# A change to a kernel

A Trainium2 kernel in Tile. Each change is traced through the code before it is run; then its result is given, and at the end why.

## The inputs

From the reference program:

~~~python
kernel_name = 'mk_xattn_seq_d1_seqx_r4_28c815'
~~~

The reference program's inputs, by name, type and shape:

~~~text
x: float32 [128, 128, 256]
ctx_1024: float32 [128, 128, 256]
L0_xattn_Wq: float32 [256, 256]
L0_xattn_bq: float32 [256]
L0_xattn_Wk: float32 [256, 256]
L0_xattn_bk: float32 [256]
L0_xattn_Wv: float32 [256, 256]
L0_xattn_bv: float32 [256]
L0_xattn_Wo: float32 [256, 256]
L0_xattn_bo: float32 [256]
L0_xattn_ln1_g: float32 [256]
L0_xattn_ln1_b: float32 [256]
L0_xattn_W1: float32 [256, 1024]
L0_xattn_b1: float32 [1024]
L0_xattn_W2: float32 [1024, 256]
L0_xattn_b2: float32 [256]
L0_xattn_ln2_g: float32 [256]
L0_xattn_ln2_b: float32 [256]
~~~

## The kernel

This version passes the check below. Parts that the changes do not touch are left out, as marked.

~~~python
import collections
from contextlib import ExitStack
import concourse.bass as bass
import concourse.tile as tile
from concourse import mybir
from concourse.masks import make_identity
from concourse._compat import with_exitstack
F32 = mybir.dt.float32
AF = mybir.ActivationFunctionType
ALU = mybir.AluOpType
AX = mybir.AxisListType
P = 128
# ... lines 13 to 37 left out
):
    nc = tc.nc
    B, S, D = x.shape
    assert S == P
    DFF = W1.shape[1]
    H = 16
    DK = D // H
    KC = D // P
    FC = DFF // P
    TP = 2 * P
    NS = P // 32
    HH = H // 2
    NP = B // 2
    HP = P // 2
# ... lines 52 to 56 left out
    const = ctx.enter_context(tc.tile_pool(name="const", bufs=1))
    loads = ctx.enter_context(tc.tile_pool(name="loads", bufs=3))
    proj = ctx.enter_context(tc.tile_pool(name="proj", bufs=2))
    soft = ctx.enter_context(tc.tile_pool(name="soft", bufs=1))
    ffn = ctx.enter_context(tc.tile_pool(name="ffn", bufs=2))
    small = ctx.enter_context(tc.tile_pool(name="small", bufs=2))
    dram = ctx.enter_context(
        tc.tile_pool(name="dram", bufs=2, space=bass.MemoryType.DRAM)
    )
    psum = ctx.enter_context(tc.tile_pool(name="psum", bufs=1, space=bass.MemoryType.PSUM))
    states = {}
# ... lines 68 to 102 left out
    def row(v, name, at=None):
# ... lines 104 to 176 left out
    cxT = const.tile([P, KC, 2, P], F32, tag="cxT", name="cxT")
# ... lines 178 to 180 left out
        return psum.tile([P, 512], F32, tag=f"b{i}", name=name)
    def empty(n):
        for _ in range(n):
# ... lines 184 to 197 left out
    def transposed(src, name):
        pt = bank(name)
        for k in range(KC):
            for s in range(2):
                at = (2 * k + s) * P
# ... lines 203 to 206 left out
    def out_across(src, name, queue):
        n = src.shape[2]
        mid = dram.tile([NS, NS, 32, n], F32, tag=name[: name.index("_")], name=name)
# ... lines 210 to 217 left out
        st = states.setdefault(p, {})
# ... lines 219 to 223 left out
        st = states[p]
# ... lines 225 to 239 left out
        st = states[p]
# ... lines 241 to 250 left out
    def combine_wq():
        nc.gpsimd.tensor_tensor(dq, bqs_c[:, 1:2], bqs_c[:, 0:1], ALU.subtract)
        a = lambda m, k: wq[:, k, m * P : (m + 1) * P]
        nc.gpsimd.tensor_tensor(wqs[:, 0], a(1, 0), a(1, 1), ALU.add)
        nc.gpsimd.tensor_tensor(wqs[:, 1], wqs[:, 0], a(0, 0), ALU.subtract)
        nc.gpsimd.tensor_tensor(wqs[:, 2], a(0, 0), a(1, 0), ALU.subtract)
        nc.gpsimd.tensor_tensor(wqs[:, 3], a(0, 1), wqs[:, 1], ALU.subtract)
    def combine_x(p, part):
        st = states[p]
        blocks = st["xT"].rearrange("p k (s t) -> p (k s) t", s=2)
# ... lines 261 to 269 left out
    class Query:
        AT = {2: (0, 0), 6: (0, 1), 1: (0, 2), 4: (1, 0), 5: (1, 1), 7: (1, 2), 3: (1, 1)}
        def __init__(self, p, banks=(4, 7)):
            st = states[p]
            self.p, self.b, self.qs = p, st["xT"], st["qS"]
            self.qT = st["qT"] = proj.tile([P, KC, TP], F32, tag="qT", name=f"qT_{p}")
            self.where, self.ps = banks, {}
        def run(self, *which):
            a = lambda m, k: wq[:, k, m * P : (m + 1) * P]
            b = lambda k, s: self.b[:, k, s * P : (s + 1) * P]
            for w in which:
# ... lines 281 to 287 left out
                if u not in self.ps:
                    self.ps[u] = at_bank(self.where[u], f"pq_{self.p}_{u}")
                nc.tensor.matmul(
                    self.at(w), left, right, start=w in (2, 4), stop=True, skip_group_check=True,
                )
        def at(self, w, n=1):
            u, v = self.AT[w]
            return self.ps[u][:, v * P : (v + n) * P]
        def keep(self):
            self.u1 = self.qT[:, 1, :P]
            nc.scalar.activation(
                self.u1, self.at(1), AF.Identity, bias=bqs_c[:, 0:1], scale=1.0
            )
        def first(self):
            nc.vector.tensor_tensor(
                self.qT[:, 0].rearrange("p (s t) -> p s t", s=2),
                self.at(2, 2).rearrange("p (s t) -> p s t", s=2),
                self.u1[:, None, :].to_broadcast([P, 2, P]), ALU.add,
            )
        def u3_(self):
            self.u3 = self.qs[:, 2]
            nc.vector.scalar_tensor_tensor(
                self.u3, self.at(7), dq, self.qT[:, 0, P:], ALU.add, ALU.add
            )
        def second(self):
            nc.vector.tensor_tensor(
                self.qT[:, 1].rearrange("p (s t) -> p s t", s=2),
                self.at(4, 2).rearrange("p (s t) -> p s t", s=2),
                self.u3[:, None, :].to_broadcast([P, 2, P]), ALU.add,
            )
        def third(self):
            nc.vector.tensor_tensor(
                self.qT[:, 0, P:], self.qT[:, 0, P:], self.at(3), ALU.add
            )
    def project_keys(p):
        st = states[p]
        st["pk"] = project(wk, st["cT"], at_bank(0, f"pk_{p}") if p > 3 else bank(f"pk_{p}"))
    def copy_keys(p, ms=range(KC), es=range(2)):
        st = states[p]
# ... lines 327 to 336 left out
        st = states[p]
# ... lines 338 to 344 left out
    def spread_values(p, parts=range(2)):
        st = states[p]
        pv = st["pv"]
        st["vz"] = vzs[p % 2]
        for s in parts:
            nc.scalar.copy(
                st["vz"][:, s, :, 0:4:3, :],
                pv[:, s * D : (s + 1) * D].rearrange("p (r e d) -> p r e d", e=2, d=DK),
            )
    def stack_values(p, parts=range(2)):
        st = states[p]
        pv = st["pv"]
        st["vd"] = vds[p % 2]
        for e in parts:
            nc.scalar.copy(
                st["vd"][e * HP : (e + 1) * HP, :, :, e, :].rearrange("p s r d -> p (s r) d"),
                pv[:HP].rearrange("p (u e d) -> p u e d", e=2, d=DK)[:, :, e, :],
            )
    SOFT = {
        "sm_0": 0, "pT_0": 2, "sm_1": 3, "pT_1": 0, "sm_2": 1, "tb_2": 2, "pT_2": 3, "sm_3": 0,
        "tb_3": 1, "pT_3": 2, "sm_4": 3, "tb_4": 0, "pT_4": 3, "sm_5": 1, "tb_5": 2, "pT_5": 3,
        "sm_6": 0, "tb_6": 1, "pT_6": 0,
# ... lines 367 to 375 stand in the diff
            st["sm"] = wide(f"sm_{p}")
        at, n = (0, P) if hi else (H * P, HP)
        return st["sm"][:, at : at + H * n].rearrange("p (h j) -> p h j", j=n)
    def maxima(p, hi):
        st = states[p]
        if ("nmx", hi) not in st:
            st["nmx", hi] = small.tile([P, H], F32, tag=f"nmx{hi}", name=f"nmx{hi}_{p}")
        return st["nmx", hi]
    def scores(p, hi):
        st = states[p]
        n = P if hi else HP
        sps = [at_bank(r, f"pss{hi}_{p}_{r}") for r in range(NS)]
        for m in range(KC):
            for s in range(2):
                first = s * P
                for r in range(NS):
                    strip = slice(32 * r, 32 * r + 32)
                    nc.tensor.matmul(
                        sps[r][
                            s * HP : (s + 1) * HP, m * 2 * n : (m + 1) * 2 * n
                        ].rearrange("p (e j) -> p e j", e=2),
                        st["qT"][strip, m, first + hi * HP : first + hi * HP + HP],
# ... lines 398 to 401 left out
    def scores_both(p):
        st = states[p]
        for hi in range(2):
            st["sps", hi] = [
                at_bank(r if hi else (6, 7, 4, 5)[r], f"pss{hi}_{p}_{r}") for r in range(NS)
            ]
            one, two = (0, 1), (2, 3)
        for strips, hi, m in (
            (two, 0, 0), (one, 1, 0), (two, 0, 1), (one, 1, 1),
            (two, 1, 0), (two, 1, 1), (one, 0, 0), (one, 0, 1),
        ):
            n = P if hi else HP
            for s in range(2):
                for r in strips:
                    strip, first = slice(32 * r, 32 * r + 32), s * P
                    nc.tensor.matmul(
                        st["sps", hi][r][
                            s * HP : (s + 1) * HP, m * 2 * n : (m + 1) * 2 * n
                        ].rearrange("p (e j) -> p e j", e=2),
                        st["qT"][strip, m, first + hi * HP : first + hi * HP + HP],
# ... lines 422 to 424 left out
    def mask(p, hi, rs):
        st = states[p]
        n = P if hi else HP
        no = neg.rearrange("p u j -> p (u j)") if hi else neg[:, 1, :]
        for r in rs:
            nc.vector.tensor_tensor(
                probabilities(p, hi)[:, 4 * r : 4 * r + 4, :],
                st["sps", hi][r][:, : 4 * n].rearrange("p (n j) -> p n j", j=n),
                no[:, None, :].to_broadcast([P, 4, n]),
# ... lines 434 to 436 left out
        st = states[p]
# ... lines 438 to 440 left out
    def less(p, hi, part):
        st = states[p]
        n = P if hi else HP
        sm, nmx = probabilities(p, hi), maxima(p, hi)
        nc.gpsimd.tensor_tensor(
            sm[:, part, :], sm[:, part, :],
            nmx[:, part, None].to_broadcast([P, part.stop - part.start, n]), ALU.add,
        )
    def exponential(p, hi, part):
        sm = probabilities(p, hi)
        nc.scalar.activation(sm[:, part, :], sm[:, part, :], AF.Exp)
    ALL, ONE, TWO = slice(0, H), slice(0, HH), slice(HH, H)
    def totals(p, hi, part):
        st = states[p]
        if ("su", hi) not in st:
            st["su", hi] = small.tile([P, H], F32, tag=f"sa{hi}", name=f"sa{hi}_{p}")
        nc.vector.tensor_reduce(st["su", hi][:, part], probabilities(p, hi)[:, part, :], AX.X, ALU.add)
        reciprocal(p, hi, part)
    def sums(p, hi, part):
        st = states[p]
        sm = probabilities(p, hi)
        n = sm.shape[2]
        rs = st.pop(("rs", hi, part.start))
        nc.gpsimd.tensor_tensor(
            sm[:, part, :], sm[:, part, :],
            rs[:, :, None].to_broadcast([P, part.stop - part.start, n]), ALU.mult,
        )
    def reciprocal(p, hi, part):
        st = states[p]
        rs = small.tile([P, H], F32, tag=f"rs{hi}", name=f"rs{hi}_{p}_{part.start}")
        rs = st["rs", hi, part.start] = rs[:, part]
        nc.vector.reciprocal(rs, st["su", hi][:, part])
    def turn(p, hi, t):
        st = states[p]
        if "tb" not in st:
            st["tb"] = wide(f"tb_{p}").rearrange("p (j n) -> p j n", j=NS)
        at = (t if hi else 2) * 256
        nc.vector.transpose(
            st["tb"][:, :, at : at + 256].rearrange("p j (n a) -> p n j a", a=32),
            probabilities(p, hi).rearrange("p h j -> p (h j)")[:, t * 1024 : (t + 1) * 1024].rearrange(
                "p (n j a) -> p n j a", j=NS, a=32
            ),
        )
    def send(p, t):
        st = states[p]
        if "pT" not in st:
            pT = st["pT whole"] = wide(f"pT_{p}").rearrange("p (i n) -> p i n", i=NS)
            st["pT"] = pT.rearrange("p i (n a) -> p i n a", a=32)
        at = slice(256 * t, 256 * t + 256)
        mid = st["through", t] = dram.tile([NS, 32, NS, 256], F32, tag=f"pTt{t}", name=f"pTt{t}_{p}", bufs=1)
        nc.sync.dma_start(mid.rearrange("i b j n -> (i b) j n"), st["tb"][:, :, at])
    def fetch(p, t):
        st = states[p]
        mid = st.pop(("through", t))
        for j in range(NS):
            nc.sync.dma_start(
                st["pT whole"][32 * j : 32 * j + 32, :, 256 * t : 256 * t + 256],
                mid[:, :, j].rearrange("i b n -> b i n"),
            )
    def bring(p, queue, which):
        st = states[p]
        if "pT" not in st:
            pT = st["pT whole"] = wide(f"pT_{p}").rearrange("p (i n) -> p i n", i=NS)
            st["pT"] = pT.rearrange("p i (n a) -> p i n a", a=32)
        for u in which:
            i, j = u // NS, u % NS
            queue.dma_start(
                st["pT whole"][32 * j : 32 * j + 32, i, :], st["tb"][32 * i : 32 * i + 32, j, :]
            )
    def turned(p, hi, t):
        st = states[p]
        sm = probabilities(p, hi).rearrange("p h j -> p (h j)")
        pt = st["pt", hi, t] = bank(f"ptp{hi}_{p}_{t}")
        for i in range(4):
            at = (4 * t + i) * P
            nc.tensor.transpose(pt[:, i * P : (i + 1) * P], sm[:, at : at + P], ident)
    def untile(p, hi, t):
        st = states[p]
        if "pT" not in st:
            pT = wide(f"pT_{p}").rearrange("p (i n) -> p i n", i=NS)
            st["pT"] = pT.rearrange("p i (n a) -> p i n a", a=32)
        n = 4 * t if hi else H + 4 * t
        nc.scalar.copy(
            st["pT"][:, :, n : n + 4, :].rearrange("p i n a -> p n i a"),
            st.pop(("pt", hi, t)).rearrange("p (n i a) -> p n i a", i=NS, a=32),
        )
    def weigh(p):
        st = states[p]
        pT = st.pop("pT")
        pc = at_bank(7, f"pc_{p}") if p > 1 else bank(f"pc_{p}")
        for m in range(KC):
            for s in range(2):
                at = (m * 2 + s) * P
                for j in range(NS):
                    nc.tensor.matmul(
                        pc[32 * j : 32 * j + 32, at : at + HP],
                        st["vd"][:, s, 4 * m + j].rearrange("p e d -> p (e d)"),
                        pT[:, 2 * s : 2 * s + 2, H + 2 * j + m, :],
                        start=True, stop=True,
                    )
            for s in range(2):
                at = (m * 2 + s) * P
                for e in range(2):
                    for j in range(NS):
                        nc.tensor.matmul(
                            pc[32 * j : 32 * j + 32, at + HP : at + P],
                            st["vz"][:, s, 4 * m + j, 2 * e : 2 * e + 2, :].rearrange(
                                "p e d -> p (e d)"
                            ),
                            pT[:, 2 * s : 2 * s + 2, 4 * j + 2 * m + e, :],
# ... lines 551 to 557 stand in the diff
        st = states[p]
        po = st["po"] = at_bank(5, f"po_{p}") if p > 1 else bank(f"po_{p}")
        for s in range(2):
            for k in range(KC):
                nc.tensor.matmul(
                    po[:, s * D : (s + 1) * D], cxT[:, k, s, :], wo[:, k, :],
                    start=(k == 0), stop=(k == KC - 1),
                )
    def stats(p, t, i):
        st = states[p]
        mv = st["mv", i] = small.tile([P, 2, 2], F32, tag=f"mv{i}", name=f"mv{i}_{p}")
        for s in range(2):
            bs = small.tile([P, 6], F32, tag="bs", name=f"bs{i}_{p}_{s}", bufs=4)
            nc.vector.bn_stats(bs, t[:, s])
            nc.vector.bn_aggr(mv[:, s], bs)
    def deviation(p, i):
        st = states[p]
        ve = small.tile([P, 2, 1], F32, tag=f"ve{i}", name=f"ve{i}_{p}")
        sd = st["sd", i] = small.tile([P, 2, 1], F32, tag=f"sd{i}", name=f"sd{i}_{p}")
        nc.gpsimd.tensor_scalar(ve, st["mv", i][:, :, 1:2], LN_EPS, None, ALU.add)
        nc.gpsimd.tensor_tensor(sd, ve, power[:, :2], ALU.pow)
    def both_stats(first, second, between=None):
        tag = f"{first[0] if first else 0}_{second[0] if second else 0}"
        mv = small.tile([P, 4, 2], F32, tag="mv", name=f"mv_{tag}")
        sd = small.tile([P, 4, 1], F32, tag="sd", name=f"sd_{tag}")
        nb = small.tile([P, 4, 1], F32, tag="nb", name=f"nb_{tag}")
        bs = small.tile([P, 4, 6], F32, tag="bsb", name=f"bsb_{tag}")
        u = 0
        for ps, i, t in ((second, 2, "t2"), (first, 1, "t1")):
            for p in ps:
                for s in range(2):
                    nc.vector.bn_stats(bs[:, u + s], states[p][t][:, s])
                for v, of in (("mv", mv), ("sd", sd), ("nb", nb)):
                    states[p][v, i] = of[:, u : u + 2]
# ... lines 592 to 601 left out
    def both_shifts(mv, sd, nb):
        n = mv.shape[1]
        deviations(mv, sd, nb)
        nc.gpsimd.tensor_tensor(nb, mv[:, :, 0:1], sd, ALU.mult)
        nc.gpsimd.tensor_tensor(nb, nb, minus[:, :n], ALU.mult)
    def attention_sum(p):
        st = states[p]
        t1 = st["t1"] = ffn.tile([P, 2, D], F32, tag="t1", name=f"t1_{p}")
        nc.vector.tensor_tensor(
            t1, st.pop("po").rearrange("p (s d) -> p s d", s=2), st.pop("xb"), ALU.add
        )
    def attention_stats(p):
        stats(p, states[p]["t1"], 1)
        deviation(p, 1)
    def norm1(p, parts=range(2)):
        st = states[p]
        x1 = st["x1"] = st["t1"]
        t1, mv, sd = x1, st["mv", 1], st["sd", 1]
        for s in parts:
            if p != 1:
                nc.scalar.activation(
                    x1[:, s], t1[:, s], AF.Identity, bias=st["nb", 1][:, s], scale=sd[:, s]
                )
                continue
            nc.vector.tensor_scalar(
                x1[:, s], t1[:, s], mv[:, s, 0:1], sd[:, s], ALU.subtract, ALU.mult
            )
    def residual1(p, engine=nc.gpsimd, parts=range(2)):
        st = states[p]
        if 0 in parts:
# ... lines 632 to 635 left out
            engine.tensor_tensor(
                st["t2"], st["x1"], g1_r[:, None, :].to_broadcast([P, 2, D]), ALU.mult
            )
        if 1 in parts:
            engine.tensor_tensor(
                st["t2"], st["t2"], be1b_r[:, None, :].to_broadcast([P, 2, D]), ALU.add
            )
    def shift(p, i):
        st = states[p]
        nb = st["nb", i] = small.tile([P, 2, 1], F32, tag=f"nb{i}", name=f"nb{i}_{p}")
        for s in range(2):
            nc.gpsimd.tensor_scalar(
                nb[:, s], st["mv", i][:, s, 0:1], st["sd", i][:, s], -1.0, ALU.mult, ALU.mult
            )
    def scale_and_shift(p):
        st = states[p]
# ... lines 652 to 654 left out
        st = states[p]
# ... lines 656 to 660 left out
    def finish(p, parts=range(2)):
        t2 = states[p]["t2"]
        if 0 in parts:
            nc.gpsimd.tensor_tensor(t2, t2, g2_r[:, None, :].to_broadcast([P, 2, D]), ALU.mult)
        if 1 in parts:
            nc.gpsimd.tensor_tensor(t2, t2, be2_r[:, None, :].to_broadcast([P, 2, D]), ALU.add)
    def norm2_apart(p, at, parts=range(2)):
        st = states[p]
        t2, sd, nb = st["t2"], st["sd", 2], st["nb", 2]
        ps = once("pb", p, lambda: at_bank(at, f"pb_{p}").rearrange("p (s d) -> p s d", s=2))
# ... lines 671 to 680 left out
    def store(p):
# ... lines 682 to 697 left out
    def copy_b1():
        ps = states.pop("b1")
        for j in range(NS):
            at = slice(32 * j, 32 * j + 1)
# ... lines 702 to 720 left out
    def add_values():
        nc.scalar.copy(bov_r, states.pop("bv")[:, :D])
# ... lines 723 to 728 left out
    def block_x1(p):
        st = states[p]
        tb = st["tbx"] = ffn.tile([P, NS, 4 * 32], F32, tag="tbx", name=f"tbx_{p}", bufs=1)
        nc.vector.transpose(
            tb.rearrange("p j (u a) -> p u j a", a=32),
            st["x1"].rearrange("p s (k j a) -> p (s k) j a", k=KC, a=32),
        )
    def leave_x1(p):
        st = states[p]
        st["mid"] = out_across(st["tbx"], f"x1t_{p}", nc.sync)
    def fetch_x1(p):
        st = states[p]
        x1T = ffn.tile([P, NS, 4 * 32], F32, tag="x1T", name=f"x1T_{p}")
        back(x1T, st.pop("mid"), nc.sync)
        st["x1T"] = x1T.rearrange("p i (s k a) -> p s i k a", s=2, k=KC)
    def x1_blocks(p):
        states[p]["ptn"] = transposed(states[p]["x1"], f"ptn_{p}").rearrange(
            "p (k s i a) -> p k s i a", k=KC, s=2, i=NS
        )
    def x1_untile(p, k):
        st = states[p]
        if "x1T" not in st:
            x1T = ffn.tile([P, NS, 4 * 32], F32, tag="x1T", name=f"x1T_{p}")
# ... lines 752 to 756 left out
    def hidden(p, f, at=None):
        st = states[p]
        ph = st["ph", f] = bank(f"ph_{p}_{f}")
# ... lines 760 to 769 left out
        st = states[p]
# ... lines 771 to 777 left out
    def second(p, s, fs=range(FC), pad=0):
        st = states[p]
        if s == 0 and fs[0] == 0:
            st["py"] = at_bank(6, f"py_{p}")
        for f in fs:
# ... lines 783 to 786 left out
            for _ in range(pad):
                nc.tensor.nop(hint="pad", nofuse=True)
    def second_sum(p):
        st = states[p]
        t2 = st["t2"]
        nc.vector.tensor_tensor(t2, st.pop("py").rearrange("p (s d) -> p s d", s=2), t2, ALU.add)
    def mask_high(p, rs):
        st = states[p]
        for r in rs:
            ps = st["sps", 1][r].rearrange("p (n j) -> p n j", j=P)
            nc.vector.tensor_tensor(
                ps[:, :, HP:], ps[:, :, HP:], neg[:, 1, None, :].to_broadcast([P, 4, HP]), ALU.add
# ... lines 799 to 804 left out
    def mask_one(p, r):
        st = states[p]
        ps = st["sps", 1][r].rearrange("p (n j) -> p n j", j=P)
        nc.vector.tensor_tensor(
            ps[:, :, HP:], ps[:, :, HP:], neg[:, 1, None, :].to_broadcast([P, 4, HP]), ALU.add
        )
    def maximum_one(p, r):
        st = states[p]
# ... lines 813 to 815 left out
        )
    def low_maximum(p):
        st = states[p]
# ... lines 819 to 831 stand in the diff
        wt = const.tile([P, 4, FC // 2, P], F32, tag="wt", name="wt")
        wts.append(wt)
        w = w2.rearrange("p (k e) (h d) -> p e h k d", e=2, h=2)
# ... lines 835 to 839 left out
        st = states[p]
# ... lines 841 to 854 left out
    def once(kind, p, make):
        st = states[p]
        if kind not in st:
            st[kind] = make()
        return st[kind]
# ... lines 860 to 893 left out
    def sum_of_seven(p, part):
        st = states[p]
        t = st["t2"].rearrange("p s (h d) -> p (s h) d", h=2)
        to, of = {
# ... lines 898 to 900 left out
        of = st[of]
        if part == 3:
            of = of.rearrange("p (n d) -> p n d", d=P)
        elif part == 5:
            of = of[:, None, :].to_broadcast([P, 2, P])
        nc.vector.tensor_tensor(to, to, of, ALU.add)
# ... lines 907 to 914 left out
    def combine_normed(p, parts=(0, 2, 1, 3)):
        st = states[p]
        x1T = st["x1T"]
        if "xS" not in st:
            st["xS"] = ffn.tile([P, 4, NS, 32], F32, tag="xS", name=f"xS_{p}", bufs=1)
# ... lines 920 to 929 left out
    class Hidden:
# ... lines 931 to 943 left out
        def of(self, which):
            which = self.ONTO.get(which, which)
            if which not in self.banks:
                self.banks[which] = at_bank(self.WHERE[which], f"phs_{self.p}_{which}")
            return self.banks[which]
# ... lines 949 to 951 left out
        def product(self, which):
            raw = lambda s, k: self.st["x1T"][:, s, :, k, :]
            given = lambda k, e: lambda i: w1[:, k, (2 * i + e) * P : (2 * i + e + 1) * P]
            xs, ws = lambda i: self.st["xS"][:, i], lambda n: (lambda i: w1t[:, n, i])
# ... lines 956 to 977 left out
        def add5(self):
# ... lines 979 to 983 left out
        def add2(self):
# ... lines 985 to 993 left out
        st = states[p]
        py = st["py", s] = at_bank(6, f"py_{p}_{s}")
# ... lines 996 to 1001 left out
        st = states[p]
# ... lines 1003 to 1006 left out
    states[0] = {}
    for which, first in (("c", c_first[:, 0:2]), ("x", tokens_of[0][:, 0:2])):
        st = states[0]
# ... lines 1010 to 1062 left out
    def first_tokens(p, which):
        st = states.setdefault(p, {})
        at = slice(2 * p, 2 * p + 2)
# ... lines 1066 to 1068 left out
        st = states[p]
# ... lines 1070 to 1079 left out
    class Joint:
        def __init__(self, p):
# ... lines 1082 to 1085 left out
            self.bs = small.tile([P, 4, 6], F32, tag="bsb", name=f"bsb_{p}")
        def stats(self, i):
            of, t, u = self.parts[i]
            for s in range(2):
                nc.vector.bn_stats(self.bs[:, u + s], states[of][t][:, s])
        def aggregate(self, i):
            of, t, u = self.parts[i]
            for v in (u, u + 1):
                nc.vector.bn_aggr(self.mv[:, v], self.bs[:, v])
            for v, tile_ in (("mv", self.mv), ("sd", self.sd), ("nb", self.nb)):
                states[of][v, i] = tile_[:, u : u + 2]
# ... lines 1097 to 1115 left out
    def first_queries(p):
        if p > 7:
            return query(p).run(2, 6, 1)
        st = states[p + 1]
        st["qT"] = proj.tile([P, KC, TP], F32, tag="qT", name=f"qT_{p + 1}")
        st["pq"] = project(wq, st["xT"], at_bank(4, f"pq_{p + 1}"))
# ... lines 1122 to 1124 left out
    def step_tables():
        ops = {
# ... lines 1127 to 1131 left out
            "q3": lambda p: p > 7 and query(p).run(3),
# ... lines 1133 to 1135 left out
            "S2": lambda p: second7(p).run(2),
            "S3": lambda p: second7(p).run(3),
            "S4": lambda p: second7(p).run(4),
            "S5": lambda p: second7(p).run(5),
# ... lines 1140 to 1142 left out
            "H2": lambda p: hidden7(p).run(2),
            "H3": lambda p: hidden7(p).run(3),
            "H4": lambda p: hidden7(p).run(4),
            "H5": lambda p: hidden7(p).run(5),
            "H6": lambda p: hidden7(p).run(6),
# ... lines 1148 to 1165 left out
            "exp8": lambda p: exponential_by_head(p, 1, (8, 9), True),
            "exp10": lambda p: exponential_by_head(p, 1, (10, 11), True),
            "exp12": lambda p: exponential_by_head(p, 1, (12, 13), True),
            "exp14": lambda p: exponential_by_head(p, 1, (14, 15), True),
            "lexp0": lambda p: exponential_by_head(p, 0, (0, 1), True),
            "lexp2": lambda p: exponential_by_head(p, 0, (2, 3), True),
            "lexp4": lambda p: exponential_by_head(p, 0, (4, 5), True),
            "lexp6": lambda p: exponential_by_head(p, 0, (6, 7), True),
            "lexp8": lambda p: exponential_by_head(p, 0, (8, 9), True),
            "lexp10": lambda p: exponential_by_head(p, 0, (10, 11), True),
            "lexp12": lambda p: exponential_by_head(p, 0, (12, 13), True),
            "lexp14": lambda p: exponential_by_head(p, 0, (14, 15), True),
# ... lines 1178 to 1180 left out
            "qU3": lambda p: p > 7 and query(p).u3_(),
            "qC2": lambda p: p > 7 and query(p).second(),
            "qC12": lambda p: p > 7 and query(p).third(),
            "qs02": lambda p: p > 7 and combine_x(p + 1, 0),
            "qs1": lambda p: p > 7 and combine_x(p + 1, 1),
            "qs3": lambda p: p > 7 and combine_x(p + 1, 2),
            "k00": lambda p: copy_keys(p + 1, (0,), (0,)),
            "k01": lambda p: copy_keys(p + 1, (0,), (1,)),
            "k10": lambda p: copy_keys(p + 1, (1,), (0,)),
            "k11": lambda p: copy_keys(p + 1, (1,), (1,)),
            "vz0": lambda p: spread_values(p, (0,)),
            "vz1": lambda p: spread_values(p, (1,)),
# ... lines 1193 to 1196 left out
            "hs1": lambda p: combine_hidden(p - 4, POOL_ALONE, (1,)),
            "hs3": lambda p: combine_hidden(p - 4, POOL_ALONE, (3,)),
            "xs0": lambda p: combine_normed(p - 3, (0,)),
# ... lines 1200 to 1211 stand in the diff
            "xT": lambda p: ahead(p, "x"),
            "cT": lambda p: ahead(p, "c"),
            "t1": lambda p: attention_sum(p - 2),
            "st2": lambda p: joint(p).stats(2),
            "st1": lambda p: joint(p).stats(1),
            "ag2": lambda p: joint(p).aggregate(2),
            "ag1": lambda p: joint(p).aggregate(1),
            "shifts": lambda p: joint(p).shifts(),
            "n1a": lambda p: norm1(p - 2, (0,)),
            "n1b": lambda p: norm1(p - 2, (1,)),
            "n2a": lambda p: norm2(p - 5, (0,)),
            "n2b": lambda p: norm2(p - 5, (1,)),
            "add0": lambda p: second7(p).add(0),
            "add1": lambda p: second7(p).add(1),
            "add2": lambda p: second7(p).add(2),
            "add3": lambda p: second7(p).add(3),
            "add4": lambda p: second7(p).add(4),
            "add5": lambda p: second7(p).add(5),
            "Hkeep": lambda p: hidden7(p).keep(),
            "Hkeep2": lambda p: hidden7(p).keep2(),
            "Hu3": lambda p: hidden7(p).u3(),
            "Hadd2": lambda p: hidden7(p).add2(),
            "Hadd3": lambda p: hidden7(p).add3(),
            "Hadd4": lambda p: hidden7(p).add4(),
            "Hadd5": lambda p: hidden7(p).add5(),
# ... lines 1237 to 1240 left out
            "relu4": lambda p: hidden7(p).relu(4),
            "relu5": lambda p: hidden7(p).relu(5),
            "relu6": lambda p: hidden7(p).relu(6),
# ... lines 1244 to 1249 left out
            "store": lambda p: store(p - 5),
# ... lines 1251 to 1259 left out
        order = (
            ("load", 0), ("scores", 0), ("low2", 0), ("low3", 0), ("q261", 0), ("low0", 0), ("mask0", 0),
            ("low1", 0), ("max0", 0), ("qkeep", 0), ("relu3", 1), ("exp2", 0), ("out", 0), ("mask1", 0),
# ... lines 1263 to 1280 stand in the diff
        return ops, order
    ops, order = step_tables()
    def steps(first, last):
        for slot in range(first, last + 1):
# ... lines 1285 to 1288 left out
        st = states[NP - 1]
        py = st["last", s] = at_bank(5 + s, f"py_last_{s}")[:, :D]
# ... lines 1291 to 1295 left out
    def last_sum(s):
        st = states[NP - 1]
        if ("mv", 2) not in st:
            st["mv", 2] = small.tile([P, 2, 2], F32, tag="mv2", name="mv_last")
            st["sd", 2] = small.tile([P, 2, 1], F32, tag="sd2", name="sd_last")
        py = st["last", s]
        nc.vector.tensor_tensor(py, py, st["t2"][:, s], ALU.add)
        bs = small.tile([P, 6], F32, tag="bs", name=f"bs_last_{s}", bufs=4)
# ... lines 1304 to 1306 left out
        st = states[NP - 1]
# ... lines 1308 to 1310 left out
    def last_scale(s):
        st = states[NP - 1]
        py = st["last", s]
        nc.vector.scalar_tensor_tensor(
            py, py, st["mv", 2][:, s, 0:1], g2_r, ALU.subtract, ALU.mult
        )
    def last_shift(s):
        st = states[NP - 1]
        nc.vector.scalar_tensor_tensor(
            st["t2"][:, s], st["last", s], st["sd", 2][:, s], be2_r, ALU.mult, ALU.add
# ... lines 1321 to 1342 left out
    maximum(0, 1, ONE)
    less(0, 1, ONE)
    scores(0, 0)
    maximum(0, 1, TWO)
    mask(0, 0, (0,))
    queries(1)
    exponential(0, 1, ONE)
    values(1)
    keep_queries(1, 0)
    less(0, 1, TWO)
    exponential(0, 1, TWO)
# ... lines 1354 to 1357 left out
    maximum(0, 0, ALL)
    less(0, 0, ALL)
    totals(0, 1, ONE)
    totals(0, 1, TWO)
    sums(0, 1, ONE)
    sums(0, 1, TWO)
    spread_values(1, (0,))
    exponential(0, 0, ALL)
# ... lines 1366 to 1371 left out
    totals(0, 0, ALL)
# ... lines 1373 to 1379 left out
    maximum(1, 1, ONE)
# ... lines 1381 to 1384 left out
    sums(0, 0, ALL)
# ... lines 1386 to 1391 left out
    maximum(1, 1, TWO)
# ... lines 1393 to 1771 left out
    stats(4, states[4]["t1"], 1)
# ... lines 1773 to 1778 left out
    store(0)
# ... lines 1780 to 1795 left out
    ops["xT"](7)
    ops["qs02"](8)
    totals(6, 1, ONE)
    sums(6, 1, ONE)
# ... lines 1800 to 1809 left out
    totals(6, 1, TWO)
# ... lines 1811 to 1817 left out
    totals(6, 0, ALL)
# ... lines 1819 to 1825 left out
    ops["qs1"](8)
    sums(6, 1, TWO)
# ... lines 1828 to 1831 left out
    ops["qs3"](8)
    sums(6, 0, ALL)
# ... lines 1834 to 1852 left out
    ops["S5"](7)
# ... lines 1854 to 1865 left out
    ops["v"](7)
    ops["add1"](7)
    ops["exp8"](7)
# ... lines 1869 to 1875 stand in the diff
    ops["exp14"](7)
    ops["S2"](7)
    ops["S6"](7)
    ops["S4"](7)
# ... lines 1880 to 1885 left out
    ops["lexp12"](7)
    ops["lexp8"](7)
    ops["k00"](7)
# ... lines 1889 to 1902 stand in the diff
    ops["xs3"](7)
    ops["cT"](7)
    ops["xT"](8)
    ops["k10"](7)
    ops["vz0"](7)
    ops["vz1"](7)
    ops["k11"](7)
# ... lines 1910 to 1912 left out
    ops["Hkeep2"](7)
    ops["turn1"](7)
    ops["add4"](7)
    ops["Hu3"](7)
    ops["shifts"](7)
    ops["n1b"](7)
    ops["n1a"](7)
    ops["tbx"](7)
    ops["lexp14"](7)
    ops["H5"](7)
    ops["H2"](7)
    ops["lexp2"](7)
    ops["H4"](7)
# ... lines 1926 to 1938 stand in the diff
    ops["relu4"](7)
    ops["weigh"](8)
    ops["relu0"](7)
    ops["ctx"](8)
    ops["turn0"](7)
    ops["relu3"](7)
    ops["relu2"](7)
    ops["relu1"](7)
    ops["scores"](8)
    ops["low2"](8)
    ops["q261"](8)
    ops["low3"](8)
    ops["out"](8)
    ops["relu5"](7)
# ... lines 1953 to 1959 stand in the diff
    ops["mask1"](8)
    ops["mask0"](8)
# ... lines 1962 to 1966 left out
    ops["exp14"](8)
    ops["S1"](8)
    ops["S2"](8)
    ops["S4"](8)
    ops["q457"](8)
    ops["exp4"](8)
    ops["add0"](8)
    ops["exp6"](8)
    ops["max0"](8)
    ops["exp2"](8)
    ops["max2"](8)
    ops["turn2"](7)
    ops["exp0"](8)
    ops["qC1"](8)
    ops["exp8"](8)
    ops["lowmax"](8)
    ops["exp10"](8)
# ... lines 1984 to 1991 stand in the diff
    ops["hs0"](8)
    ops["hs1"](8)
    ops["hs2"](8)
    ops["xs0"](8)
    ops["hs3"](8)
# ... lines 1997 to 2003 stand in the diff
    ops["q3"](8)
    ops["br0"](7)
# ... lines 2006 to 2011 left out
    ops["t1"](8)
    ops["qC12"](8)
    ops["st2"](8)
    ops["cT"](8)
    ops["st1"](8)
    ops["add2"](8)
    ops["ag1"](8)
    ops["ag2"](8)
    ops["k"](8)
    ops["S5"](8)
    ops["Hkeep"](8)
    ops["H6"](8)
# ... lines 2024 to 2030 left out
    ops["lexp12"](8)
    ops["vz1"](8)
    ops["lexp2"](8)
    ops["lexp10"](8)
    ops["lexp0"](8)
# ... lines 2036 to 2042 stand in the diff
    ops["lexp4"](8)
    ops["turn1"](8)
    ops["shifts"](8)
    ops["x1g"](8)
# ... lines 2047 to 2052 stand in the diff
    ops["Hadd5"](8)
    ops["xs3"](8)
# ... lines 2055 to 2061 stand in the diff
    ops["n1b"](8)
    ops["k10"](8)
    ops["vz0"](8)
    ops["H3"](8)
    ops["Hadd3"](8)
    ops["n2b"](8)
    ops["weigh"](9)
    ops["n2a"](8)
# ... lines 2070 to 2076 stand in the diff
    ops["turn2"](8)
    ops["x1out"](8)
    ops["x1in"](8)
# ... lines 2080 to 2083 left out
    ops["relu6"](8)
    ops["relu0"](8)
    ops["relu4"](8)
# ... lines 2087 to 2092 left out
    ops["store"](59)
# ... lines 2094 to 2118 left out
    ops["qU3"](61)
    ops["qC2"](61)
    ops["v"](61)
    ops["exp2"](61)
    ops["exp0"](61)
    ops["xs1"](61)
    ops["exp8"](61)
# ... lines 2126 to 2136 stand in the diff
    ops["exp12"](61)
    ops["S2"](61)
    ops["S4"](61)
    ops["q3"](61)
    ops["st1"](61)
# ... lines 2142 to 2148 left out
    ops["ag1"](61)
    ops["shifts"](61)
    ops["k11"](61)
    ops["hs2"](61)
    ops["Hkeep"](61)
    ops["k10"](61)
    ops["lexp6"](61)
    ops["xs3"](61)
    ops["H6"](61)
# ... lines 2158 to 2162 left out
    ops["qC12"](61)
    ops["lexp2"](61)
    ops["Hkeep2"](61)
    ops["S5"](61)
    ops["H5"](61)
    ops["xT"](61)
    ops["add2"](61)
    ops["Hu3"](61)
    ops["add1"](61)
# ... lines 2172 to 2178 stand in the diff
    ops["lexp8"](61)
    ops["lexp14"](61)
    ops["lexp10"](61)
    ops["x1g"](61)
    ops["lexp0"](61)
    ops["k01"](61)
# ... lines 2185 to 2195 stand in the diff
    ops["Hadd2"](61)
    ops["Hadd3"](61)
    ops["weigh"](62)
    ops["Hadd4"](61)
    ops["relu6"](61)
    ops["relu3"](61)
# ... lines 2202 to 2213 stand in the diff
    ops["out"](62)
    ops["relu0"](61)
    ops["low2"](62)
    ops["relu2"](61)
    ops["relu5"](61)
# ... lines 2219 to 2221 left out
    ops["relu4"](61)
# ... lines 2223 to 2227 left out
    ops["store"](60)
    ops["x1in"](61)
    ops["xs2"](62)
# ... lines 2231 to 2238 left out
    ops["xs1"](62)
    ops["S1"](62)
    ops["mask3"](62)
    ops["low1"](62)
    ops["v"](62)
    ops["max3"](62)
    ops["exp8"](62)
    ops["turn2"](61)
    ops["mask0"](62)
    ops["add0"](62)
    ops["turn1"](61)
    ops["exp10"](62)
    ops["exp12"](62)
    ops["n2b"](61)
    ops["qkeep"](62)
    ops["vz1"](62)
    ops["qC1"](62)
    ops["exp14"](62)
# ... lines 2257 to 2259 left out
    ops["Hkeep"](62)
    ops["S6"](62)
    ops["S2"](62)
    ops["S4"](62)
# ... lines 2264 to 2268 left out
    ops["qU3"](62)
    ops["qC2"](62)
    ops["add3"](62)
    ops["H6"](62)
    ops["lexp12"](62)
    ops["q3"](62)
# ... lines 2275 to 2281 stand in the diff
    ops["S5"](62)
    ops["t1"](62)
    ops["br4"](61)
    ops["S7"](62)
    ops["br8"](61)
    ops["br12"](61)
# ... lines 2288 to 2300 stand in the diff
    ops["br0"](61)
# ... lines 2302 to 2319 stand in the diff
    ops["k00"](62)
    ops["n1b"](62)
    ops["k11"](62)
# ... lines 2323 to 2325 left out
    ops["H4"](62)
# ... lines 2327 to 2332 left out
    ops["turn2"](62)
    ops["br0"](62)
    ops["store"](61)
# ... lines 2336 to 2338 left out
    ops["n2b"](62)
# ... lines 2340 to 2342 left out
    ops["relu6"](62)
    add_bo(62)
    ops["relu4"](62)
    ops["relu2"](62)
    ops["relu5"](62)
# ... lines 2348 to 2384 left out
    w59.add(1)
    h60.run(6)
    exponential_by_head(63, 1, (6, 7), True)
# ... lines 2388 to 2394 stand in the diff
    residual1(60, nc.gpsimd, (0,))
    exponential_by_head(63, 1, (12, 13), True)
    h60.keep()
    h60.run(5)
    low_maximum(63)
    h60.u2()
    h60.run(7)
    norm1(61, (1,))
# ... lines 2403 to 2409 stand in the diff
    exponential_by_head(63, 0, (8, 9), True)
    exponential_by_head(63, 0, (0, 1), True)
    exponential_by_head(63, 0, (10, 11), True)
    exponential_by_head(63, 0, (4, 5), True)
    exponential_by_head(63, 0, (6, 7), True)
# ... lines 2415 to 2423 stand in the diff
    combine_normed(60, (3,))
    h60.u3()
# ... lines 2426 to 2443 stand in the diff
    turn(63, 0, 0)
    combine_normed(61, (2,))
# ... lines 2446 to 2482 left out
    ops["store"](62)
    combine_hidden(60, POOL_ALONE, (0,))
    combine_hidden(60, POOL_ALONE, (1,))
    h61.add2()
# ... lines 2487 to 2502 left out
    h61.add5()
# ... lines 2504 to 2552 left out
    h62.add2()
    residual1(62, nc.gpsimd, (0,))
    h62.add5()
# ... lines 2556 to 2699 left out
~~~

## The check

Each version is built for the chip and then run in the instruction-level simulator with its race detector on. The run must end, and the outputs must be finite and agree with the reference within bounds. A version can fail by a data race, a semaphore race, a deadlock, NaN or inf, wrong values, a read of memory that it has not written, or a refusal by the build. The simulator fills memory that was never written with NaN and refuses most reads of bytes that still belong to an earlier tile. Tile gives a tile its slot at its first write; tiles of one tag take their slots in the order in which the code first writes them, while other ready work may be reordered; a deadlock over slots is found when the kernel is built.

## Change 1, to the kernel above

~~~diff
--- before.py
+++ after.py
@@ -367,9 +367,15 @@
     }
     def wide(name):
         kind, p = name.split("_")
-        turn_ = 3 * (int(p) - 7) + ("sm", "tb", "pT").index(kind)
-        at = SOFT[name] if name in SOFT else (2, 3, 1, 0)[turn_ % 4]
+        at = SOFT[name] if name in SOFT else {"sm": 2, "tb": 1, "pT": 0}[kind]
         return soft.tile([P, NS * (H + HH) * 32], F32, tag=f"wide{at}", name=name)
+    spare = {}
+    def aside(at, n):
+        if not spare:
+            spare[0] = soft.tile([P, NS * (H + HH) * 32], F32, tag="wide3", name="aside")
+        return spare[0][:, at : at + n]
+    def weight_sums(p):
+        return aside(2048 + 32 * (p % 2), 32)
     def probabilities(p, hi):
         st = states[p]
         if "sm" not in st:
@@ -551,7 +557,29 @@
                             start=(e == 0), stop=(e == 1),
                         )
         st["pc"] = pc
+    def divide(p):
+        ws = aside(2112, 32)
+        nc.vector.reciprocal(ws, weight_sums(p))
+        nc.vector.transpose(aside(2144 + 32 * (p % 2), 32), ws)
+    def send_divisors(p):
+        mid = states[p]["divisors"] = dram.tile([32, NS, 32], F32, tag="rt", name=f"rt_{p}")
+        nc.sync.dma_start(
+            mid.rearrange("c b t -> b c t"), aside(2144 + 32 * (p % 2), 32)
+        )
+    def fetch_divisors(p):
+        mid = states[p].pop("divisors").rearrange("(k w) b t -> k (w b t)", w=4)
+        nc.sync.dma_start(
+            aside(512 * (p % 2), 512), mid[:, None, :].to_broadcast([HH, DK, 512])
+        )
     def context(p):
+        if p > 6:
+            pc = states[p].pop("pc").rearrange("p (m s i) -> p m s i", m=KC, s=2)
+            by = aside(512 * (p % 2), 512).rearrange("p (m l s t) -> p m l s t", m=KC, l=2, s=2)
+            for l, at in ((0, slice(1, HP)), (1, slice(HP, P))):
+                nc.vector.tensor_tensor(
+                    cxT[:, :, :, at], pc[:, :, :, at], by[:, :, l, :, at.start - l * HP :], ALU.mult
+                )
+            return
         pc = states[p].pop("pc").rearrange("p (u i) -> p u i", i=P)
         nc.scalar.copy(cxT.rearrange("p m s i -> p (m s) i")[:, :, 1:], pc[:, :, 1:])
     def attention_out(p):
@@ -819,13 +847,13 @@
         nc.vector.tensor_reduce(maxima(p, 0), probabilities(p, 0), AX.X, ALU.max, negate=True)
     def exponential_by_head(p, hi, heads, summed=False):
         st = states[p]
-        if summed and ("su", hi) not in st:
-            st["su", hi] = small.tile([P, H], F32, tag=f"sa{hi}", name=f"sa{hi}_{p}")
         sm, nmx = probabilities(p, hi), maxima(p, hi)
         for h in heads:
             src = st["sps", 1][h // 4][:, h % 4 * P : h % 4 * P + P] if hi else sm[:, h, :]
+            u = 8 * (h // 4) + 4 * (h % 2) + 2 * (h % 4 // 2) + hi
+            of = lambda h: weight_sums(p)[:, u : u + 1]
             nc.scalar.activation(sm[:, h, :], src, AF.Exp, bias=nmx[:, h : h + 1], scale=1.0, **(
-                {"accum_out": st["su", hi][:, h : h + 1]} if summed else {}
+                {"accum_out": of(h)} if summed else {}
             ))
     wts = []
     def combine_w2():
@@ -1200,12 +1228,9 @@
             "xs2": lambda p: combine_normed(p - 3, (2,)),
             "xs1": lambda p: combine_normed(p - 3, (1,)),
             "xs3": lambda p: combine_normed(p - 3, (3,)),
-            "rcp1": lambda p: reciprocal(p, 1, ONE),
-            "rcp2": lambda p: reciprocal(p, 1, TWO),
-            "rcp0": lambda p: reciprocal(p, 0, ALL),
-            "sum1": lambda p: (sums(p, 1, ONE), p == 7 and combine_wq()),
-            "sum2": lambda p: sums(p, 1, TWO),
-            "sum0": lambda p: sums(p, 0, ALL),
+            "rcp": lambda p: divide(p),
+            "rout": lambda p: send_divisors(p),
+            "rin": lambda p: fetch_divisors(p),
             "turn0": lambda p: turn(p, 1, 0),
             "turn1": lambda p: turn(p, 1, 1),
             "turn2": lambda p: turn(p, 0, 0),
@@ -1263,18 +1288,18 @@
             ("max1", 0), ("q457", 0), ("hs2", 0), ("S1", 0), ("exp0", 0), ("k", 0), ("exp6", 0), ("exp4", 0),
             ("x1b", 1), ("hs0", 0), ("fin2", 2), ("hs1", 0), ("hs3", 0), ("xs0", 0), ("mask2", 0),
             ("mask3", 0), ("max2", 0), ("add0", 0), ("lowmax", 0), ("qC1", 0), ("exp10", 0), ("max3", 0),
-            ("qU3", 0), ("t1", 0), ("exp8", 0), ("rcp1", 0), ("lexp0", 0), ("xT", 0), ("exp14", 0),
+            ("qU3", 0), ("t1", 0), ("exp8", 0), ("lexp0", 0), ("xT", 0), ("exp14", 0),
             ("exp12", 0), ("lexp6", 0), ("v", 0), ("vd1", 0), ("H1", 0), ("lexp4", 0), ("S6", 0),
-            ("lexp2", 0), ("Hkeep", 0), ("k01", 0), ("lexp12", 0), ("vz1", 0), ("rcp2", 0), ("S2", 0),
-            ("qC2", 0), ("st1", 0), ("ag1", 0), ("q3", 0), ("S4", 0), ("add2", 0), ("qC12", 0), ("sum2", 0),
-            ("S5", 0), ("store", 2), ("xs1", 0), ("sum1", 0), ("H6", 0), ("xs2", 0), ("xs3", 0),
+            ("lexp2", 0), ("Hkeep", 0), ("k01", 0), ("lexp12", 0), ("vz1", 0), ("S2", 0),
+            ("qC2", 0), ("st1", 0), ("ag1", 0), ("q3", 0), ("S4", 0), ("add2", 0), ("qC12", 0),
+            ("S5", 0), ("store", 2), ("xs1", 0), ("H6", 0), ("xs2", 0), ("xs3", 0),
             ("turn1", 0), ("add1", 0), ("S3", 0), ("add3", 0), ("S7", 0), ("st2", 0), ("H7", 0), ("ag2", 0),
             ("H5", 0), ("turn0", 0), ("add4", 0), ("cT", 0), ("shifts", 0), ("k00", 0), ("lexp10", 0),
-            ("lexp14", 0), ("lexp8", 0), ("Hkeep2", 0), ("n1a", 0), ("n1b", 0), ("k11", 0), ("n2b", 0),
-            ("rcp0", 0), ("add5", 0), ("Hu3", 0), ("H2", 0), ("Hadd5", 0), ("H4", 0), ("Hadd2", 0),
+            ("lexp14", 0), ("lexp8", 0), ("rcp", 0), ("rout", 0), ("rin", 0), ("Hkeep2", 0), ("n1a", 0), ("n1b", 0), ("k11", 0), ("n2b", 0),
+             ("add5", 0), ("Hu3", 0), ("H2", 0), ("Hadd5", 0), ("H4", 0), ("Hadd2", 0),
             ("Hadd4", 0), ("H3", 0), ("tbx", 0), ("Hadd3", 0), ("weigh", -1), ("k10", 0), ("vd0", 0),
             ("relu2", 0), ("n2a", 0), ("vz0", 0), ("relu1", 0), ("ctx", -1), ("relu0", 0), ("relu7", 0),
-            ("relu6", 0), ("relu4", 0), ("relu5", 0), ("qs02", -1), ("qs1", -1), ("qs3", -1), ("sum0", 0),
+            ("relu6", 0), ("relu4", 0), ("relu5", 0), ("qs02", -1), ("qs1", -1), ("qs3", -1),
             ("bo", 0), ("turn2", 0), ("fin1", 0), ("x1g", 0), ("x1out", 0), ("br0", 0), ("x1in", 0),
             ("br12", 0), ("br4", 0), ("br8", 0),
         )
@@ -1869,7 +1894,6 @@
     ops["hs3"](7)
     ops["exp10"](7)
     turn(6, 1, 1)
-    ops["rcp1"](7)
     ops["H1"](7)
     ops["ag2"](7)
     ops["add0"](7)
@@ -1889,14 +1913,12 @@
     ops["Hkeep"](7)
     ops["t1"](7)
     ops["xs0"](7)
-    ops["rcp2"](7)
     ops["st1"](7)
     ops["add2"](7)
     ops["xs1"](7)
     ops["ag1"](7)
     ops["add3"](7)
     ops["xs2"](7)
-    ops["sum2"](7)
     ops["S7"](7)
     ops["H6"](7)
     ops["add5"](7)
@@ -1926,13 +1948,15 @@
     ops["Hadd5"](7)
     ops["lexp0"](7)
     ops["lexp6"](7)
+    ops["rcp"](7)
+    ops["rout"](7)
+    ops["rin"](7)
     ops["Hadd2"](7)
     ops["k01"](7)
-    ops["sum1"](7)
+    combine_wq()
     ops["vd1"](7)
     ops["vd0"](7)
     ops["H3"](7)
-    ops["rcp0"](7)
     ops["Hadd4"](7)
     ops["Hadd3"](7)
     ops["relu6"](7)
@@ -1953,7 +1977,6 @@
     ops["relu7"](7)
     ops["x1g"](7)
     ops["x1b"](7)
-    ops["sum0"](7)
     ops["mask3"](8)
     ops["max3"](8)
     ops["low0"](8)
@@ -1984,8 +2007,6 @@
     ops["v"](8)
     ops["qU3"](8)
     ops["qC2"](8)
-    ops["rcp1"](8)
-    ops["rcp2"](8)
     ops["x1out"](7)
     ops["x1in"](7)
     ops["load"](8)
@@ -1997,7 +2018,6 @@
     ops["xs2"](8)
     ops["xs1"](8)
     ops["S6"](8)
-    ops["sum1"](8)
     ops["bo"](8)
     ops["H1"](8)
     store(1)
@@ -2036,7 +2056,6 @@
     ops["k11"](8)
     ops["add5"](8)
     ops["Hkeep2"](8)
-    ops["sum2"](8)
     ops["n2b"](7)
     ops["lexp8"](8)
     ops["vd1"](8)
@@ -2047,6 +2066,9 @@
     ops["n1a"](8)
     ops["Hu3"](8)
     ops["lexp14"](8)
+    ops["rcp"](8)
+    ops["rout"](8)
+    ops["rin"](8)
     ops["H4"](8)
     ops["add4"](8)
     ops["H2"](8)
@@ -2055,7 +2077,6 @@
     ops["qs02"](9)
     ops["Hadd4"](8)
     ops["qs1"](9)
-    ops["rcp0"](8)
     ops["Hadd2"](8)
     ops["k00"](8)
     ops["k01"](8)
@@ -2070,7 +2091,6 @@
     ops["tbx"](8)
     ops["relu5"](8)
     ops["ctx"](9)
-    ops["sum0"](8)
     ops["qs3"](9)
     ops["fin1"](7)
     ops["fin1"](8)
@@ -2126,11 +2146,9 @@
     ops["t1"](61)
     ops["k"](61)
     ops["exp10"](61)
-    ops["rcp1"](61)
     ops["xs2"](61)
     ops["H1"](61)
     ops["add0"](61)
-    ops["sum1"](61)
     ops["exp14"](61)
     ops["cT"](61)
     ops["fin2"](60)
@@ -2172,7 +2190,6 @@
     ops["Hadd5"](61)
     ops["S3"](61)
     ops["add4"](61)
-    ops["rcp2"](61)
     ops["vz1"](61)
     ops["S7"](61)
     ops["H2"](61)
@@ -2185,11 +2202,13 @@
     ops["lexp12"](61)
     ops["n1a"](61)
     ops["H3"](61)
-    ops["sum2"](61)
     ops["add5"](61)
     ops["n1b"](61)
     ops["n2a"](61)
     ops["lexp4"](61)
+    ops["rcp"](61)
+    ops["rout"](61)
+    ops["rin"](61)
     ops["vd0"](61)
     ops["H4"](61)
     ops["st2"](62)
@@ -2202,12 +2221,10 @@
     ops["ctx"](62)
     ops["relu1"](61)
     ops["tbx"](61)
-    ops["rcp0"](61)
     ops["ag2"](62)
     ops["qs02"](62)
     ops["qs1"](62)
     ops["qs3"](62)
-    ops["sum0"](61)
     ops["x1b"](61)
     ops["scores"](62)
     ops["low3"](62)
@@ -2275,7 +2292,6 @@
     ops["lexp0"](62)
     ops["H7"](62)
     ops["lexp10"](62)
-    ops["rcp1"](62)
     ops["add2"](62)
     ops["qC12"](62)
     ops["lexp4"](62)
@@ -2288,13 +2304,11 @@
     ops["Hkeep2"](62)
     ops["st1"](62)
     ops["lexp2"](62)
-    ops["sum1"](62)
     ops["H5"](62)
     ops["ag1"](62)
     ops["vd0"](62)
     ops["add1"](62)
     ops["shifts"](62)
-    ops["rcp2"](62)
     ops["Hu3"](62)
     ops["add5"](62)
     ops["lexp6"](62)
@@ -2302,18 +2316,18 @@
     ops["lexp8"](62)
     ops["S3"](62)
     ops["lexp14"](62)
+    ops["rcp"](62)
+    ops["rout"](62)
+    ops["rin"](62)
     ops["k"](62)
     ops["k01"](62)
     ops["n1a"](62)
     ops["vd1"](62)
     ops["turn0"](62)
-    ops["sum2"](62)
     ops["Hadd5"](62)
     ops["xs3"](62)
-    ops["rcp0"](62)
     ops["fin2"](61)
     ops["add4"](62)
-    ops["sum0"](62)
     ops["turn1"](62)
     ops["H2"](62)
     ops["Hadd2"](62)
@@ -2388,7 +2402,6 @@
     exponential_by_head(63, 1, (0, 1), True)
     maximum_one(63, 3)
     exponential_by_head(63, 1, (14, 15), True)
-    reciprocal(63, 1, ONE)
     h60.run(4)
     both_shifts(*j61)
     w59.run(3)
@@ -2403,7 +2416,6 @@
     norm1(61, (0,))
     w59.add(2)
     w59.run(7)
-    reciprocal(63, 1, TWO)
     ops["br12"](62)
     ops["br8"](62)
     ops["br4"](62)
@@ -2415,9 +2427,11 @@
     exponential_by_head(63, 0, (12, 13), True)
     exponential_by_head(63, 0, (14, 15), True)
     exponential_by_head(63, 0, (2, 3), True)
+    divide(63)
+    send_divisors(63)
+    fetch_divisors(63)
     w59.add(4)
     block_x1(61)
-    sums(63, 1, TWO)
     w59.add(3)
     h60.run(2)
     weigh(62)
@@ -2426,18 +2440,15 @@
     turn(63, 1, 1)
     h60.add5()
     h60.add4()
-    sums(63, 1, ONE)
     w59.add(5)
     h60.add2()
     ops["fin1"](62)
     context(62)
     h60.run(3)
-    reciprocal(63, 0, ALL)
     leave_x1(61)
     send(63, 1)
     fetch_x1(61)
     values(63)
-    sums(63, 0, ALL)
     attention_out(62)
     turn(63, 1, 0)
     h60.add3()
~~~

### Trace

**Step 1. The diff, hunk by hunk.**
- `wide`: from p = 7 the four rotating slots become fixed: `sm` on wide2, `tb` on wide1, `pT` on wide0. One tile `aside` takes wide3.
- `divide`, `send_divisors`, `fetch_divisors` are new: Vector reciprocal and transpose, a DRAM tile tagged `rt`, two sync DMAs. `context` for p > 6 becomes two Vector multiplies into `cxT`.
- `exponential_by_head`: `accum_out` goes to column `u` of `weight_sums(p)`.
- Tables and calls: the `rcp*`/`sum*` names go, `rcp`/`rout`/`rin` come, `combine_wq()` is called directly. The tail for pair 63 changes the same way.

**Step 2. Do the regions of `aside` fit and stay apart?**
The tile has 4·(16+8)·32 = 3072 columns. Fetched divisors take 0..511 or 512..1023 by parity. Sums take 2048..2079 or 2080..2111. `ws` takes 2112..2143. Transposes take 2144..2175 or 2176..2207. These are disjoint and below 3072. Reuse two pairs later hits the same tracked tile, so exp of pair 9 writing pair 7's sums waits on `divide(7)`. The wide3 tag already had this shape, so space does not grow.

**Step 3. Are all 32 sums written before the reciprocal reads them?**
`u = 8 * (h // 4) + 4 * (h % 2) + 2 * (h % 4 // 2) + hi`: h=0 gives 0 and 1; h=1 gives 4 and 5; h=2 gives 2 and 3; h=15 gives 24+4+2+hi = 30 and 31. All 32 columns are distinct and covered.
In the table, exp 2,0,6,4,10,8,14,12 and lexp 0,6,4,2,12,10,14,8 all precede `("rcp", 0)`. In slot 7, `rcp` follows `lexp6`; the removed `rcp0`, which needed every low sum, stood only after `Hadd2`, `k01`, `sum1`, `vd1`, `vd0`, `H3`, none of them an exponential. Slot 8 has H4 to qs1 between, also none. Slot 61 has vd0 to tbx, slot 62 has k to xs3, the tail has no exponential after `exponential_by_head(63, 0, (2, 3), True)`. So no read of an unwritten column follows: the NaN suspicion closes on these lines.

**Step 4. Does the divisor meet the right head and row?**
Transposing each 32×32 block puts, at partition 32b+c, column t, the reciprocal for row 32b+t and column c. `mid[c, b, t]` holds it. Fetch reads `(k w) b t -> k (w b t)`, w = 4, repeated over DK = 16 partitions. Partition 16k+d therefore has c = 4k+w, with k = 2(h//4)+h%2 and w = 2m+hi.
`scores` puts head 4r+2m+e in strip r, chunk m. `weigh` writes `pc[32 * j : 32 * j + 32, ...]` from `4 * j + 2 * m + e`, with e choosing the 16-row half. So k = 2j+e agrees. Middle trip: h=6 is j=1, m=1, e=0, k=2, partitions 32..47, w = 2+hi. It matches.
Free offset: w·128 + row, row = s·64 + t. The view `(m l s t)` gives 256m + 128l + 64s + t, with l = hi. It matches.

**Step 5. The shapes in `context`.**
l=0: `slice(1, HP)` is 63 columns, and `by[..., 1:]` is 63. l=1: `slice(HP, P)` is 64 and the offset is 64−64 = 0, giving 64. Each operand is [128, 2, 2, 63 or 64], three free dims. Only `pc` lies in PSUM, which meets the limit of one PSUM tensor input that the Trainium skill's "PSUM — Partial Sum Buffer" gives. Output is SBUF. Column 0 was skipped before too (`[:, :, 1:]`).

**Step 6. Is normalization applied exactly once?**
Pairs 7 and up lose `sums`, and `context` tests `p > 6`. Pair 6 keeps `totals(6, ...)` and `sums(6, ...)`, and its context takes the copy path. `ops["ctx"](9)` is in slot 8, `ops["ctx"](62)` in slot 61, offset −1 beside rcp in the table, so ctx works two below its argument: context(7) comes in slot 8, after `rin(7)`. The tail fetches 63 before its context. No missing key shows. All six removed names are removed in slots 7, 8, 61, 62, and three reciprocals and three sums in the tail.

**Step 7. Does a single slot for `sm` deadlock?**
In slot 8, `exp2(8)` precedes `turn2(7)`, and slot 62 has `mask0(62)` and `exp10(62)` around `turn1(61)`. Before, sm_7 and sm_8 had different slots. Now both take wide2 with bufs=1, so sm_8's first write waits for sm_7's release, which needs `turn(7, 0, 0)`, later in code.
Is it a cycle? `turn` reads only sm_7 and writes tb_7; neither needs sm_8. tb_7 is on wide1 after tb_6, released by the fill of pT_6 and not by anything of pair 8. The ready turn may be scheduled ahead of the blocked write. The two orders differ, but no edge leads back; cost is time.

**Step 8. The other slots.**
pT_7 (wide0) follows pT_6, read by weigh(6), which is `ops["weigh"](8)` in slot 7; `br0(7)` comes in slot 8. tb_8 waits for the br of 7; those read tb_7 and write pT_7. tb_63 waits for `br12/br8/br4(62)`, printed before its turns. The chain sm → tb → pT → weigh goes forward only.
`aside` never releases wide3. Its earlier tenants are sm_1, pT_2, sm_4, pT_4, pT_5. If pT_5 were first written after exp of 7 in code it would deadlock. The lines that fill pT_5 are left out; weigh(6) in slot 7 puts pair 5's weigh a slot earlier, so pT_5 should precede.

**Step 9. The new DMAs.**
`mid.rearrange("c b t -> b c t")` is [4, 32, 32] against an SBUF [128, 32]; the fetch is [8, 16, 512] against [128, 512]. Element counts agree, 4096 and 65536, and flattened order agrees: (b c) is the partition, (k d) is the partition. SBUF sides step partitions in dim 0 only. Whether the builder takes unequal ranks with equal counts is unseen; the Trainium skill does not say. "DMA: Bandwidth & Descriptors" lets a source repeat, so the zero step is legal. The DRAM tile carries write-then-read order through Tile, since queue order alone would not.

**Step 10. `combine_wq()` and the removed waits.**
It stands where `sum1(7)` called it, before slot 8's queries. `turn` formerly waited on the Pool multiply; now it waits on the exponentials, its direct producers under tracking.

**Step 11. Weighing.**
No certain fault was met. The riskiest new access is sm_{p+1} on the slot whose turn is later in code; it closes on `turn` touching only sm_p and tb_p. Residual risks are the ranks of the two DMAs (a refusal) and pT_5's hidden order (deadlock). The forecast is a pass.

Verdict before the run: it passes the check (chance of passing: 75 in 100).

### Result

The version deadlocked.

~~~text
DeadlockException: Deadlock detected!
Tile sm_8_2390 (needed by I-2391, InstTensorTensor from kernel.py::436) is waiting for a slot of tag 'wide2' of pool 'soft' (bufs=1); all of that tag's slots are held by sm_7_2068.
Tile pq_9_0_2393 (needed by I-2394, InstMatmult from kernel.py::290) is waiting for a slot of tag 'b4' of pool 'psum' (bufs=1); all of that tag's slots are held by pss0_8_2_2352.
If the tiles on a line above must be live at the same time, raise bufs= for their tag or give some of them another tag.
  line 2706, in kernel: with _tile.TileContext(nc) as tc:
~~~

## Why change 1 failed

Another version passed the same check. Against the failing version:

~~~diff
--- before.py
+++ after.py
@@ -1969,6 +1969,7 @@
     ops["relu2"](7)
     ops["relu1"](7)
     ops["scores"](8)
+    ops["turn2"](7)
     ops["low2"](8)
     ops["q261"](8)
     ops["low3"](8)
@@ -1998,7 +1999,6 @@
     ops["max0"](8)
     ops["exp2"](8)
     ops["max2"](8)
-    ops["turn2"](7)
     ops["exp0"](8)
     ops["qC1"](8)
     ops["exp8"](8)
@@ -2226,6 +2226,8 @@
     ops["qs1"](62)
     ops["qs3"](62)
     ops["x1b"](61)
+    ops["turn1"](61)
+    ops["turn2"](61)
     ops["scores"](62)
     ops["low3"](62)
     ops["out"](62)
@@ -2260,10 +2262,8 @@
     ops["v"](62)
     ops["max3"](62)
     ops["exp8"](62)
-    ops["turn2"](61)
     ops["mask0"](62)
     ops["add0"](62)
-    ops["turn1"](61)
     ops["exp10"](62)
     ops["exp12"](62)
     ops["n2b"](61)
~~~

The change fixes `"sm": 2` for every pair from 7 on, so sm_7 and sm_8 share tag wide2 with bufs=1. The message says I-2391, a TensorTensor, needs sm_8 while sm_7_2068 holds that slot. Line 436 is the masking add in `mask`: its `nc.vector.tensor_tensor(` is line 430 of the printed kernel, and the hunk in `wide` moves it six lines down. It is likely reached from `ops["low2"](8)`, whose definition is left out, the first low step after `ops["scores"](8)`.

The last printed read of sm_7 is `ops["turn2"](7)`, written far later, after `ops["max2"](8)`. Both are Vector instructions. sm_7 is freed only after that turn, and the build did not place the turn ahead of the blocked write. That the blocked write holds the turn back is inferred from the message and the repair.

The second line follows: `(6, 7, 4, 5)[r]` puts pss0_8_2 in bank 4, its reader is the blocked add, so pq_9_0 of `ops["q261"](8)` cannot get b4.

In the kernel before change 1, `(2, 3, 1, 0)[turn_ % 4]` gave sm_7 wide2 and sm_8 wide0. Hunks 1 and 2 move `turn2` of 7 before `low2` of 8. Hunks 3 and 4 move `turn1` and `turn2` of 61 before `scores` and `low3` of 62, a repeat of the inversion that the build never reached. This is a cure: the last read now precedes the next first write.

On a chip. The build stops while the instructions are being ordered, so no program exists and nothing reaches a chip.

The trace in hindsight. Step 7 put the right question and closed it wrongly: "The ready turn may be scheduled ahead of the blocked write." The build did not place the turn ahead of the blocked write. It also took `exp2(8)` as the reference point, whereas `ops["low2"](8)`, right after `ops["scores"](8)`, appears to be sm_8's earlier first write. Listing first writes and last reads of wide2 in code order gives low2 of 8, then turn2 of 7, with one slot: an inversion printed in the code.

Bank 4 was not visited either, though `scores_both` prints the map that ties low2 to the next `q261`.

Step 8's "The chain sm → tb → pT → weigh goes forward only" is false for the same reason, as sm_8's first write stood before sm_7's last read; pairs 61 and 62 had it too, in the lines of slot 62. Step 11 named that very access as riskiest and then rested on step 7. Its two residual doubts, the DMA ranks and pT_5, stand unchanged in the version that passed.

To carry over. When a change makes consecutive tiles share a tag with bufs=1, list each tile's last reader and the next tile's first writer in code order, in the hand-ordered slots as well as the table. If the writer comes first on the same engine, do not count on reordering to save it.
